# A change to a kernel

A Trainium2 kernel in raw Bass. Each change is traced through the code before it is run; then its result is given, and at the end why.

## The inputs

The reference program's inputs, by name, type and shape:

~~~text
x: float32 [64, 32, 256]
ctx_1024: float32 [64, 257, 256]
mask_BxS2_bf1: bool [64, 257]
L0_xattn_ln_x_g: float32 [256]
L0_xattn_ln_x_b: float32 [256]
L0_xattn_ln_l_g: float32 [256]
L0_xattn_ln_l_b: float32 [256]
L0_xattn_qn_g: float32 [64]
L0_xattn_kn_g: float32 [64]
L0_xattn_Wq: float32 [256, 1024]
L0_xattn_Wkv: float32 [256, 2048]
L0_xattn_Wout: float32 [1024, 256]
L0_xattn_bout: float32 [256]
L0_attn_Wq: float32 [256, 256]
L0_attn_Wk: float32 [256, 256]
L0_attn_Wv: float32 [256, 256]
L0_attn_Wo: float32 [256, 256]
L0_attn_qn_w: float32 [16]
L0_attn_kn_w: float32 [16]
L0_ffn_gate_w: float32 [256, 64]
L0_ffn_shared_gate_w: float32 [256, 1]
L0_ffn_shared_gate_up_w: float32 [256, 1024]
L0_ffn_shared_down_w: float32 [512, 256]
L0_ffn_expert_gate_up_w: float32 [64, 256, 256]
L0_ffn_expert_down_w: float32 [64, 128, 256]
L1_xattn_wq: float32 [256, 16, 64]
L1_xattn_wk: float32 [256, 16, 64]
L1_xattn_wv: float32 [256, 16, 64]
L1_xattn_wo: float32 [16, 64, 256]
L1_xattn_bo: float32 [256]
L1_attn_c_attn_w: float32 [768, 256]
L1_attn_c_attn_b: float32 [768]
L1_attn_q2l_w: float32 [32, 16]
L1_attn_q2l_b: float32 [32]
L1_attn_kv2l_w: float32 [32, 16]
L1_attn_kv2l_b: float32 [32]
L1_attn_l2o_w: float32 [16, 32]
L1_attn_l2o_b: float32 [16]
L1_attn_wqk_w: float32 [32, 32]
L1_attn_wqk_b: float32 [32]
L1_attn_cproj_w: float32 [256, 256]
L1_attn_cproj_b: float32 [256]
L1_ffn_weight: float32 [256, 256]
L1_ffn_aux_weight1: float32 [256, 256]
L1_ffn_aux_weight2: float32 [256, 256]
L1_ffn_bias: float32 [256]
~~~

## The kernel

This version passes the check below. Parts that the changes do not touch are left out, as marked.

~~~python
from collections import namedtuple
from contextlib import ExitStack, contextmanager
import numpy as np
import concourse.bass as bass
from concourse import mybir
F32 = mybir.dt.float32
BF16 = mybir.dt.bfloat16
U32 = mybir.dt.uint32
F32R = mybir.dt.float32r
U8 = mybir.dt.uint8
ALU = mybir.AluOpType
ACT = mybir.ActivationFunctionType
AX = mybir.AxisListType
P = 128
B, S, D = 64, 32, 256
NT = B * S // P
BT = P // S
FC = D // P
H, DH = 16, 64
# ... lines 20 to 27 left out
HC = H // BT
# ... lines 29 to 36 left out
class Kit:
    def __init__(self, nc, ctx, dram):
        self.nc, self.dram, self.used = nc, dram, []
        self.all = ctx.enter_context(nc.psum_tensor("banks", [P, 8, 512], F32))
        self.bank = [self.all[:, 2 * i:2 * i + 2, :] for i in range(4)]
        self.X = ctx.enter_context(nc.sbuf_tensor("residual", [P, NT, D], F32))
        self.ident = ctx.enter_context(nc.sbuf_tensor("ident", [P, P], F32))
# ... lines 44 to 57 left out
    def semaphore(self, name):
        self.used.append(self.nc.alloc_semaphore(name=name))
        return self.used[-1]
    def psum(self, i):
        return self.bank[i // 2][:, i % 2, :]
    def buffers(self, stack, **shapes):
        made = {}
        for name, (shape, dtype) in shapes.items():
            made[name] = stack.enter_context(self.nc.sbuf_tensor(f"{name}_{self.nc.next_id()}", shape, dtype))
        return named(made)
    def sems(self, stage, names):
        return named({n: self.semaphore(f"{stage}_{n}") for n in names.split()})
# ... lines 70 to 76 left out
def row_stats(nc, dve, rows, stats, mean_var, stats_done, aggr_done, base=0):
# ... lines 78 to 88 left out
        self.kit, self.nc = kit, kit.nc
# ... lines 90 to 103 left out
    def ready(self, dve, count=1):
        dve.wait_ge(self.s.rstd, count)
    def rows(self, out, n, rstd=None):
# ... lines 107 to 119 left out
def past(engine, sem, value):
    if not isinstance(value, int) or value > 0:
        engine.wait_ge(sem, value)
class KeyedFront:
    RB, QB, KEYS = 4, 4, 4
    ROWS = KF * P
    TAIL = S + LEFT
    NK = ROWS + TAIL
    def __init__(self, kit, stack, stage, weights):
        self.kit, self.weights = kit, weights
        ROWS, NK = self.ROWS, self.NK
        self.m = kit.buffers(
            stack, q=([P, self.QB, NP_, S], F32), kT=([P, 2, NP_, NK], F32), mask=([P, 2, NK], BF16), one=([P, P], BF16), tails=([P, 2, D], F32R),
            raw=([P, 2, KF, D], F32), stats=([P, KF, 6], F32), mv=([P, 2, KF, 2], F32), rstd=([P, 2, KF], F32), rows=([P, self.RB, KF, D], F32),
# ... lines 134 to 140 left out
    def raw(self, engine, n, j):
# ... lines 142 to 147 left out
    def stack(self, engine, n, j):
        d = self.kit.dram
        for at, rows in ((0, d.lat_hi_b[n]), (S, d.lat_lo_b[n]), (2 * S, d.lat_hi_b[n]), (PARTS * S, d.last_parts[n])):
            engine.dma_start(self.m.tails[at:at + rows.shape[0], j % 2, :].bitcast(F32), rows).then_inc(self.stack_in[j % 2], 16)
def keyed_vector(front, dve):
    kit, nc, m, s, wk = front.kit, front.kit.nc, front.m, front.s, front.weights.mk
    RB, KEYS, ROWS, NK = front.RB, front.KEYS, front.ROWS, front.NK
# ... lines 155 to 180 left out
    def keys(n, k, i, banks=key_bank):
# ... lines 182 to 191 left out
def keyed_pool(front, pool):
    kit, nc, m, s, wk = front.kit, front.kit.nc, front.m, front.s, front.weights.mk
    RB, KEYS, ROWS, NK = front.RB, front.KEYS, front.ROWS, front.NK
# ... lines 195 to 210 left out
def keyed_scalar(front, act):
    kit, nc, m, s, wk = front.kit, front.kit.nc, front.m, front.s, front.weights.mk
    RB, KEYS, ROWS, NK = front.RB, front.KEYS, front.ROWS, front.NK
# ... lines 214 to 237 left out
def keyed_tensor(front, pe):
    kit, nc, m, s, wk = front.kit, front.kit.nc, front.m, front.s, front.weights.mk
    RB, KEYS, ROWS, NK = front.RB, front.KEYS, front.ROWS, front.NK
# ... lines 241 to 250 left out
    def keys(n, k, i, banks=key_bank):
# ... lines 252 to 298 left out
def latent_queries(kit, cross, front, ahead):
    nc, d = kit.nc, kit.dram
    X = kit.X
# ... lines 302 to 306 left out
    with kit.stage() as st:
        m = kit.buffers(
            st, stats=([P, NT + 1, 6], F32), mv=([P, NT, 2], F32), r1=([P, NT], F32), var2=([P, NT], F32), r2=([P, NT], F32), r=([P, NT], F32),
# ... lines 310 to 313 left out
            qT=([P, 2, BT, NP_, S], F32), kT=([P, 2, BT, NP_, S], F32), last=([B, D], F32), mvl=([B, 1, 2], F32), rl=([B, 1], F32),
# ... lines 315 to 317 left out
        s = kit.sems("lat", "w_in wk_in last_in valid_in half set ident16 stats aggr eps r1 r1sq var2 r2 r gain cent ln_ready hi lo lnT_ps lnT k_ps k_sq k_copied kss "
                     "q_ps q_sq q_copied qss rq_scaled rq rk_scaled rk qh kh qT_ps qT_low qT_high kT_ps kT last_cent passed lastn last_hi last3 lastT_ps lastT kl_ps kl_sq "
                     "kl_copied kl_ss rkl_scaled rkl klh klT_ps klT masked mask_out last_out sel_in high split")
        x_in = kit.several("lat", "x_in", XP)
        ln_stored, qT_stored, kT_stored = kit.pair("lat", "ln_stored"), kit.pair("lat", "qT_stored"), kit.pair("lat", "kT_stored")
        def past(engine, sem, value):
            if not isinstance(value, int) or value > 0:
                engine.wait_ge(sem, value)
        with nc.Block(no_gpsimd_drain=True) as block:
# ... lines 327 to 380 left out
            def _(dve):
# ... lines 382 to 426 left out
                def scaled(rows, inverse, done):
                    nc.vector.tensor_tensor(rows.rearrange("p (h e) -> p h e", h=H), rows.rearrange("p (h e) -> p h e", h=H),
                                            inverse.unsqueeze(2).to_broadcast([rows.shape[0], H, DH]), ALU.mult).then_inc(done, 1)
                def queries(n, k):
                    dve.wait_ge(s.rq, n + 1)
                    dve.wait_ge(s.q_copied, n + 1)
                    scaled(m.q[:, k, :], m.rq[:, k, :], s.qh)
# ... lines 434 to 437 left out
                def queries_T(n, k, stores):
                    dve.wait_ge(qT_stored[k], stores * 16)
                    dve.wait_ge(s.qT_ps, n * 2 + 1)
                    nc.vector.tensor_scalar(m.qT[:, k, :, 0:HP, :], kit.psum(6).rearrange("p (a b t) -> p b a t", a=HP, b=BT), m.gain[:, 2:3], None, ALU.mult).then_inc(s.qT_low, 1)
# ... lines 442 to 591 left out
            def _(act):
# ... lines 593 to 614 left out
                def queries_T(n, k, stores):
                    act.wait_ge(qT_stored[k], stores * 16)
                    act.wait_ge(s.qT_ps, n * 2 + 2)
                    nc.scalar.activation(m.qT[:, k, :, HP:NP_, :], kit.psum(7).rearrange("p (a b t) -> p b a t", a=HP, b=BT), ACT.Identity, scale=m.gain[:, 2:3]).then_inc(s.qT_high, 1)
                def keys_T(n, k, stores):
                    act.wait_ge(kT_stored[k], stores * 16)
                    for i, bank in enumerate((1, 6)):
                        act.wait_ge(s.kT_ps, n * 2 + (i + 1))
                        nc.scalar.copy(m.kT[:, k, :, i * HP:(i + 1) * HP, :], kit.psum(bank).rearrange("p (a b t) -> p b a t", a=HP, b=BT)).then_inc(s.kT, 1)
# ... lines 624 to 681 left out
            def _(pe):
# ... lines 683 to 696 left out
                def queries(n, k):
                    pe.wait_ge(s.lnT, n + 1)
                    past(pe, s.q_copied, n)
                    product(m.lnT[:, k], P, 4, m.wq, s.q_ps)
# ... lines 701 to 707 left out
                def queries_T(n, k):
                    pe.wait_ge(s.qh, n + 1)
                    past(pe, s.kT, n * 2)
                    columns(m.q[:, k, 0:HP * P], 6, P, s.qT_ps)
                    past(pe, s.qT_high, n)
                    columns(m.q[:, k, HP * P:INNER], 7, P, s.qT_ps)
                def keys_T(n, k):
                    pe.wait_ge(s.kh, n + 1)
                    columns(m.key[:, k, 0:HP * P], 1, P, s.kT_ps)
                    pe.wait_ge(s.qT_low, n + 1)
                    columns(m.key[:, k, HP * P:INNER], 6, P, s.kT_ps)
# ... lines 719 to 787 left out
class CrossWeights:
    def __init__(self, kit, stack, stage, keyed):
        self.kit, self.keyed = kit, keyed
        self.m = kit.buffers(stack, wv=([P, FC, INNER], F32), wo=([P, NP_, D], F32), bo=([P, D], F32))
        if keyed:
            self.mk = kit.buffers(stack, wk_hi=([P, FC, INNER], F32R), wk_lo=([P, FC, INNER], F32R), sel=([P, 2, P], BF16),
                                  g_x=([P, D], F32), b_x=([P, D], F32), heads=([P, 2, S], F32))
            self.loaded, self.count = kit.semaphore(f"{stage}_loaded"), 16 * 6
        else:
            self.mp = kit.buffers(stack, wkT=([P, NP_, D], F32))
            self.first, self.first_count = kit.semaphore(f"{stage}_first"), 16 * 2
            self.loaded, self.count = kit.semaphore(f"{stage}_loaded"), 16 * 2
# ... lines 800 to 814 left out
def cross_keyed(kit, stage, weights, front, plain, after):
    nc, d = kit.nc, kit.dram
    X, wm, wk = kit.X, weights.m, weights.mk
    RB, QB, KEYS, ROWS, TAIL, NK = front.RB, front.QB, front.KEYS, front.ROWS, front.TAIL, front.NK
# ... lines 819 to 822 left out
    with kit.stage() as st:
        own = kit.buffers(
            st, oT=([P, NP_, GT], F32), mix=([P, FC, H, GT], F32), r_hi=([P, 2, KF, D], F32R), r_lo=([P, 2, KF, D], F32R),
            score=([P, HC, NK], F32), top=([P, HC], F32), ntop=([P, HC], F32), mass=([P, HC], F32), rmass=([P, HC], F32),
# ... lines 827 to 830 left out
        score, prob_bank, mix_bank = [kit.psum(i) for i in range(HC)], [kit.psum(i) for i in range(KF + 1)], [kit.psum(3), kit.psum(4)]
# ... lines 832 to 836 left out
        LAST = NG - 1
# ... lines 838 to 842 left out
        with nc.Block(no_gpsimd_drain=True) as block:
# ... lines 844 to 1040 left out
            def _(pe):
                f = keyed_tensor(front, pe)
                def scores(n, k, j, loads):
# ... lines 1044 to 1049 left out
                    for c in range(HC):
                        at = slice(c * S, c * S + 1)
# ... lines 1052 to 1104 left out
                def tile_heads(t):
                    done = LAST * GB + (t + 1) * (GB // 2)
# ... lines 1107 to 1168 left out
def cross_plain(kit, stage, kept, weights, plain, norm, turning, after):
    nc, d = kit.nc, kit.dram
    X, wm, wkT = kit.X, weights.m, weights.mp.wkT
    RB, TB = 4, 4
    HALF = HC // 2
    GN = GT // P
    with kit.memory() as st:
        with ExitStack() as before:
            rotary = RotaryProducts(kit, before, turning)
        m = kit.buffers(
            st, mix=([P, FC, H, GT], F32), qT=([P, NP_, GT], F32), qk=([P, FC, GB, H, S], F32),
# ... lines 1180 to 1190 left out
        score, spread = kit.bank[0:2], kit.bank[2]
        ALL = range(GN)
        def turn(g):
# ... lines 1194 to 1198 left out
        def past(engine, sem, value):
            if value > 0:
                engine.wait_ge(sem, value)
# ... lines 1202 to 1206 left out
        with nc.Block(no_gpsimd_drain=True) as block:
# ... lines 1208 to 1226 left out
            def _(dve):
# ... lines 1228 to 1247 left out
                def queries_T(u, i, tiles):
                    dve.wait_ge(s.q_ps, u * 4 + i)
                    nc.vector.tensor_scalar(m.qT[:, 2 * i - 2:2 * i, span(tiles)], kit.psum(7).rearrange("p (a t) -> p a t", a=2)[:, :, span(tiles)],
                                            DH ** -0.5, None, ALU.mult).then_inc(s.q_dve, 1)
# ... lines 1252 to 1265 left out
                def queries(g):
                    for i in range(1, H, 2):
                        dve.wait_ge(s.qk_ps, g * H + (i + 1))
                        nc.vector.tensor_copy(m.qk[:, :, :, i, :], kit.psum(i % 6).rearrange("p (f b q) -> p f b q", f=FC, b=GB)).then_inc(s.qk_dve, 1)
# ... lines 1270 to 1328 left out
            def _(pool):
# ... lines 1330 to 1339 left out
                def bias(g):
# ... lines 1341 to 1393 left out
            def _(act):
# ... lines 1395 to 1397 left out
                def queries_T(u, i, tiles):
                    act.wait_ge(s.q_ps, u * 4 + i)
                    nc.scalar.mul(m.qT[:, 2 * i - 2:2 * i, span(tiles)], kit.psum(6).rearrange("p (a t) -> p a t", a=2)[:, :, span(tiles)], DH ** -0.5).then_inc(s.q_act, 1)
# ... lines 1401 to 1413 left out
                def mixed(n, j):
                    for f, done in enumerate((s.mix0, s.mix1)):
                        act.wait_ge(s.mix_ps, n * FC + (f + 1))
                        nc.scalar.activation(m.mix[:, f, :, j * S:(j + 1) * S], kit.bank[3][:, f, :].rearrange("p (h q) -> p h q", h=H), ACT.Identity,
                                             bias=m.rowsT[:, n % TB, f, CTX - 1:CTX]).then_inc(done, 1)
                def queries(g):
                    for i in range(0, H, 2):
                        act.wait_ge(s.qk_ps, g * H + (i + 1))
                        nc.scalar.copy(m.qk[:, :, :, i, :], kit.psum(i % 6).rearrange("p (f b q) -> p f b q", f=FC, b=GB)).then_inc(s.qk_act, 1)
# ... lines 1423 to 1462 left out
            def _(pe):
# ... lines 1464 to 1472 left out
                def queries_T(u, i, tiles, n):
                    pe.wait_ge(s.xlT, u + 1)
                    past(pe, (s.mix0, s.mix1)[(i - 1) % 2], n)
                    if i > 2:
                        pe.wait_ge((s.q_act, s.q_dve)[(i - 1) % 2], u * 2 + 1)
                    elif i == 2:
                        past(pe, s.q_dve, u * 2)
                    for pr in (2 * i - 2, 2 * i - 1):
                        for f in range(FC):
                            mm = nc.tensor.matmul(kit.psum(7 - i % 2)[:, pr % 2 * GT + tiles.start * P:pr % 2 * GT + tiles.stop * P], plain.queries[:, f, pr * P:(pr + 1) * P],
                                                  m.xlT[:, f, span(tiles)], start=(f == 0), stop=(f == FC - 1), skip_group_check=True)
                    mm.then_inc(s.q_ps, 1)
# ... lines 1485 to 1517 left out
                def queries(g):
                    for pr in range(NP_):
                        if pr % 2 == 0:
                            pe.wait_ge((s.q_act, s.q_dve)[pr // 2 % 2], turn(g) * 2 + pr // 4 + 1)
                        for i in (2 * pr, 2 * pr + 1):
                            if i >= 6:
                                pe.wait_ge(s.qk_dve if i % 2 else s.qk_act, g * (H // 2) + (i // 2 - 2))
                            elif i >= 4:
                                past(pe, s.p_lo, (g * GB - 2) * KF + i - 3)
                            else:
                                past(pe, s.p, g * (GB * HC) + (i + 1 - HC))
                        for f in range(FC):
                            for half in range(2):
                                at = slice(half * DH, (half + 1) * DH)
                                mm = nc.tensor.matmul(kit.psum((2 * pr + half) % 6)[:, f * GT:(f + 1) * GT], wkT[at, pr, f * P:(f + 1) * P], m.qT[at, pr, :],
                                                      start=True, stop=True)
                                if f == FC - 1:
                                    mm.then_inc(s.qk_ps, 1)
                    pe.wait_ge(s.qk_act, (g + 1) * (H // 2))
                    pe.wait_ge(s.qk_dve, (g + 1) * (H // 2))
# ... lines 1538 to 1557 left out
                def step(g, j, n, inside, more):
                    if inside:
# ... lines 1560 to 1562 left out
                        if more and j == 6:
                            queries_T(turn(g + 1), 1, ALL, n)
                            queries_T(turn(g + 1), 2, ALL, n)
# ... lines 1566 to 1569 left out
                        if more and j == 5:
                            pe.wait_ge(s.xlT, turn(g + 1) + 1)
                        if more and j == 6:
                            pe.wait_ge(s.q_act, turn(g + 1) * 2 + 1)
                            pe.wait_ge(s.q_dve, turn(g + 1) * 2 + 1)
                        mix(n)
                    elif more:
                        queries_T(turn(g + 1), 3, ALL, n)
                        queries_T(turn(g + 1), 4, ALL, n)
                        queries(g + 1)
# ... lines 1580 to 1589 left out
                for tile in ALL:
                    rows_T(0, range(tile, tile + 1), 0)
                    for i in range(1, 5):
                        queries_T(tile, i, range(tile, tile + 1), 0)
                pe.wait_ge(rotary.s.ready, 3)
                pe.wait_ge(weights.first, weights.first_count)
                queries(0)
                scores(0, 0)
                scores(0, 1)
                pe.wait_ge(weights.loaded, weights.count)
                groups(step, project)
class PlainWeights:
# ... lines 1602 to 1612 stand in the diff
        m, d = self.m, self.kit.dram
        for i, w in enumerate((d.WqT, d.WkT0, d.WvT)):
            engine.dma_start(m.w[:, :, i * D:(i + 1) * D], w.rearrange("(f p) n -> p f n", p=P)).then_inc(self.loaded, 16)
# ... lines 1616 to 1622 stand in the diff
    rotary = True
    def __init__(self, kit, stack):
        self.kit = kit
        self.m = kit.buffers(
            stack, wo=([P, FC, D], F32), bo=([P, D], F32), cos=([P, 16], F32), sin=([P, 2, 16], F32), causal=([P, S], F32), wqk=([P, P], F32), wqkb=([P, 1], F32),
            w=([P, FC, QKV], F32), b=([P, QKV], BF16))
        self.zeroed, self.loaded, self.count = kit.semaphore("rotary_zeroed"), kit.semaphore("rotary_loaded"), 16 * (5 + 8)
    def zero(self, pool):
        self.kit.nc.gpsimd.memset(self.m.wqk[:], 0.0).then_inc(self.zeroed, 1)
        self.kit.nc.gpsimd.memset(self.m.b[:], 0.0).then_inc(self.zeroed, 1)
    def load(self, engine):
# ... lines 1634 to 1637 left out
        engine.wait_ge(self.zeroed, 2)
        for j in range(4):
            engine.dma_start(m.wqk[32 * j:32 * j + 32, 32 * j:32 * j + 32], d.wqkT).then_inc(self.loaded, 16)
            engine.dma_start(m.wqkb[32 * j:32 * j + 32, :], d.wqkb.unsqueeze(1)).then_inc(self.loaded, 16)
class RotaryProducts:
    def __init__(self, kit, stack, weights):
        self.kit, self.out = kit, weights
        self.m = kit.buffers(
            stack, cw=([P, 6, D], F32), cb=([P, 6], F32), rep=([P, 2, 32], F32), bd=([P, 2, 8, 32], F32), blk=([P, P], F32),
            kvr=([32, 8, 16], F32), lor=([32, 8, 16], F32), kvb=([32, 1], F32), qlb=([P, 32], F32), klb=([P, 32], F32), lob=([P, 16], F32),
            cbb=([P, 6, P], F32), bdv=([P, P], F32), kvbb=([32, P], F32), b=([P, QKV], F32), rest=([P, QKV], F32), high=([P, QKV], BF16), mid=([P, QKV], BF16))
        self.count = 16 * 11
        self.s = kit.sems("rotary_w", "loaded m2_ps bd bdv cbb out_ps out0 out1 ready high rest mid parts")
    def load(self, engine):
        m, d, s = self.m, self.kit.dram, self.s
        for src, dst in ((d.kvb.unsqueeze(1), m.kvb[:]), (d.kv2l.unsqueeze(1).to_broadcast([32, 8, 16]), m.kvr[:]), (d.l2oT.unsqueeze(1).to_broadcast([32, 8, 16]), m.lor[:]),
                         (d.blk, m.blk[:]), (d.cw.rearrange("(c p) n -> p c n", p=P), m.cw[:])):
            engine.dma_start(dst, src).then_inc(s.loaded, 16)
        for i, src in enumerate((d.q2lT, d.kv2lT)):
            engine.dma_start(m.rep[:, i], src.unsqueeze(0).to_broadcast([8, 16, 32])).then_inc(s.loaded, 16)
        for src, dst in ((d.cb, m.cb[:]), (d.q2lb.partition_broadcast(P), m.qlb[:]), (d.kvb.partition_broadcast(P), m.klb[:]), (d.l2ob.partition_broadcast(P), m.lob[:])):
            engine.dma_start(dst, src).then_inc(s.loaded, 16)
    def take(self, dve):
        nc, kit, m, s, w = self.kit.nc, self.kit, self.m, self.s, self.out.m.w
        dve.wait_ge(s.loaded, self.count)
        for i in range(2):
            nc.vector.tensor_tensor(m.bd[:, i], m.rep[:, i].unsqueeze(1).to_broadcast([P, 8, 32]), m.blk[:].rearrange("p (j e) -> p j e", e=16)[:, :, 0:1].to_broadcast([P, 8, 32]), ALU.mult).then_inc(s.bd, 1)
# ... lines 1665 to 1673 left out
        nc, kit, s, w = self.kit.nc, self.kit, self.s, self.out.m.w
# ... lines 1675 to 1679 left out
        nc, kit, m, s = self.kit.nc, self.kit, self.m, self.s
# ... lines 1681 to 1687 left out
    def high(self, act):
        nc, m, s, bias = self.kit.nc, self.m, self.s, self.out.m.b
# ... lines 1690 to 1698 left out
    def mid(self, act):
        nc, m, s, bias = self.kit.nc, self.m, self.s, self.out.m.b
        act.wait_ge(s.rest, 1)
        nc.scalar.copy(m.mid[:], m.rest[:]).then_inc(s.mid, 1)
        nc.scalar.copy(bias[32:33, :], m.rest[32:33, :]).then_inc(s.parts, 1)
    def low(self, dve):
        nc, m, s, bias = self.kit.nc, self.m, self.s, self.out.m.b
        dve.wait_ge(s.mid, 1)
        dve.wait_ge(s.rest, 1)
        dve.wait_ge(self.out.zeroed, 2)
        nc.vector.tensor_tensor(bias[64:65, :], m.rest[64:65, :], m.mid[64:65, :], ALU.subtract).then_inc(s.parts, 1)
    def products(self, pe):
        nc, kit, m, s = self.kit.nc, self.kit, self.m, self.s
# ... lines 1712 to 1733 left out
def self_attention(kit, stage, weights, norm, ahead, extra, after):
    nc = kit.nc
    X = kit.X
    rotary, wm = weights.rotary, weights.m
    LS = S ** -0.5
# ... lines 1739 to 1759 stand in the diff
            return h % BT * HC + h // BT
        def past(engine, sem, value):
            if value > 0:
                engine.wait_ge(sem, value)
        def steps(step):
            for n in range(-6, NT + 1):
                step(n, lambda i: 0 <= n + i < NT)
        with nc.Block(no_gpsimd_drain=True) as block:
# ... lines 1768 to 1771 left out
            def _(dve):
                norm.ready(dve, NG - 1)
                def rows(n):
                    past(dve, s.xlT_ps, n - 1)
                    norm.rows(m.xl[:, n % 2, :], n).then_inc(s.xl, 1)
                def key_sums(n):
                    dve.wait_ge(s.sq, n + 1)
# ... lines 1779 to 1805 stand in the diff
                    dve.wait_ge(s.top, n + 1)
                    past(dve, s.p, n)
                    nc.vector.tensor_tensor(m.score[:].rearrange("p (a c) k -> p a c k", a=BT), score,
                                            m.top[:].rearrange("p (a c) -> p a c", a=BT).unsqueeze(3).to_broadcast([P, BT, HC, S]), ALU.subtract).then_inc(s.shift, 1)
                def softmax(n):
# ... lines 1811 to 1815 left out
                    nc.vector.tensor_tensor(m.prob[:], m.prob[:], m.rmass[:].unsqueeze(2).to_broadcast([P, H, S]), ALU.mult).then_inc(s.prob, 1)
# ... lines 1817 to 1826 left out
                def step(n, has):
                    if n == -4:
                        constants()
                    if has(1):
                        shifted(n + 1)
                    if has(-1):
                        add(n - 1)
                    if has(1):
                        softmax(n + 1)
                    if has(6):
                        if n + 6 == NT - GN:
                            norm.ready(dve, NG)
# ... lines 1839 to 1844 stand in the diff
                        else:
                            key_sums(n + 4)
                    if n == -2:
                        for t in range(NT - GN, NT):
                            norm.tile(dve, t)
                def constants():
                    dve.wait_ge(weights.loaded, weights.count)
                    if rotary:
# ... lines 1853 to 1859 stand in the diff
                def inner(n):
                    if rotary:
                        pool.wait_ge(s.lat, n * 2 + 2)
                        past(pool, s.qk, n)
                        lat, turn = (x[:].rearrange("p h (i e) -> p h i e", e=2) for x in (r.lat, r.turn))
                        for e in range(2):
                            nc.gpsimd.tensor_tensor(turn[:, :, :, e], lat[:, :, :, 1 - e], wm.sin[:, e, :].unsqueeze(1).to_broadcast([P, 2 * H, 16]), ALU.mult).then_inc(s.turned, 1)
                    else:
                        pool.wait_ge(s.ss, n + 1)
                        past(pool, s.qk, n - 1)
                        inv_root(nc, pool, kit.neg_half[:, 0:2 * H], r.rss[:, n % 2, :], r.ss[:], 1.0 / 16, float(np.finfo(np.float32).eps), ALU.add, s.scaled, n + 1, s.rss)
                def bias(n):
                    pool.wait_ge(s.xl, n + 1)
                    nc.gpsimd.tensor_tensor(X[:, n, :], X[:, n, :], wm.bo[:], ALU.add).then_inc(s.biased, 1)
                def step(n, has):
                    if rotary and has(2):
                        bias(n + 2)
                    if has(4):
                        inner(n + 4)
                    if n == 0:
                        norm.root(pool, NT - GN, GN, NG - 1)
                    if has(-2) and n % GN == 1:
                        after.root(pool, n - 3, GN, (n - 3) // GN)
                if rotary:
                    nc.gpsimd.memset(r.one[:], 1.0).then_inc(s.one, 1)
# ... lines 1885 to 1895 stand in the diff
                def rows_T(n):
                    act.wait_ge(s.xlT_ps, n + 1)
                    past(act, s.qk_ps, (n - 1) * (2 if rotary else 1))
                    nc.scalar.copy(m.xlT[:, n % 2].rearrange("p f t -> p (f t)"), kit.psum(0)[:, 0:D]).then_inc(s.xlT, 1)
                def inner(n):
                    if rotary:
                        past(act, s.turned, n * 2)
                        for i in range(2):
                            act.wait_ge(s.qk_ps, n * 2 + i + 1)
                            if i == 1:
                                act.wait_ge(s.cosed, n * 2 + 1)
                            nc.scalar.copy(r.lat[:, i * H:(i + 1) * H, :], kit.psum(2 + i).rearrange("p (h l) -> p h l", h=H)).then_inc(s.lat, 1)
                    else:
                        act.wait_ge(s.qk_ps, n + 1)
                        past(act, s.ss, n)
                        nc.scalar.activation(r.sq[:], kit.psum(2), ACT.Square).then_inc(s.sq, 1)
                        past(act, s.qk, n - 1)
                        nc.scalar.copy(r.raw[:, n % 2], kit.psum(2)).then_inc(s.raw, 1)
# ... lines 1914 to 1944 stand in the diff
                    nc.scalar.activation(m.prob[:].rearrange("p h k -> p (h k)"), m.score[:].rearrange("p h k -> p (h k)"), ACT.Exp).then_inc(s.p, 1)
                def mix_T(n):
                    act.wait_ge(s.y_ps, n + 1)
# ... lines 1948 to 1965 stand in the diff
                    if extra is not None and n == -4:
                        extra.first_copy(act)
                    if extra is not None and n == -3:
                        extra.second_copy(act)
                steps(step)
            @block.tensor
            def _(pe):
                def rows_T(n):
                    pe.wait_ge(s.xl, n + 1)
                    past(pe, s.xlT, n)
                    for f in range(FC):
                        mm = nc.tensor.transpose(kit.psum(0)[:, f * P:(f + 1) * P], m.xl[:, n % 2, f * P:(f + 1) * P], kit.ident[:])
                    mm.then_inc(s.xlT_ps, 1)
                def product(out, n, columns, bias):
                    if rotary:
                        nc.tensor.matmul(out, r.one[:], wm.b[:, columns], start=True, stop=False)
                    for f in range(FC):
                        mm = nc.tensor.matmul(out, m.xlT[:, n % 2, f, :], w[:, f, columns], start=(f == 0 and not rotary), stop=(f == FC - 1))
                    return mm
                def values(n):
                    pe.wait_ge(s.xlT, n + 1)
                    past(pe, s.x_add, n - 4)
                    past(pe, s.v, n * 2)
# ... lines 1989 to 2023 stand in the diff
                            pe.wait_ge(s.masked, 1)
# ... lines 2025 to 2034 stand in the diff
                    pe.wait_ge(s.pT, n + 1)
                    if more:
                        pe.wait_ge(s.shift, n + 2)
                    for f in range(FC):
                        for i in range(2):
                            for a in range(BT):
                                for b in range(BT):
                                    rows, part, h = slice(b * S, (b + 1) * S), slice(a * S, (a + 1) * S), f * 2 * BT + 2 * a + i
                                    mm = nc.tensor.matmul(mixed[part, b, f, :], m.v[rows, n % VB, h, :], m.pT[rows, n % 2, place(h), :],
                                                          start=(i == 0), stop=(i == 1), skip_group_check=True)
                    mm.then_inc(s.y_ps, 1)
                def output(n):
                    pe.wait_ge(s.yT, n + 1)
                    pe.wait_ge(s.v, min(n + 5, NT) * 2)
                    past(pe, s.x_add, n)
                    for f in range(FC):
                        mm = nc.tensor.matmul(kit.psum(1)[:, 0:D], m.yT[:, f, :], wm.wo[:, f, :], start=(f == 0), stop=(f == FC - 1))
                    mm.then_inc(s.o_ps, 1)
# ... lines 2053 to 2060 stand in the diff
                        output(n - 1)
# ... lines 2062 to 2068 stand in the diff
                    if extra is not None and n == -4:
                        extra.first_product(pe)
                    if extra is not None and n == -3:
                        extra.second_product(pe)
                if rotary:
                    pe.wait_ge(s.one, 1)
                pe.wait_ge(weights.loaded, weights.count)
                steps(step)
class MapWeights:
    def __init__(self, kit, stack):
        self.kit = kit
        self.m = kit.buffers(stack, wT=([P, FC, D], F32), a1T=([P, FC, D], F32), a2=([P, FC, D], F32), b=([P, D], F32), a12=([P, FC, D], F32), w=([P, FC, D], F32))
        self.loaded, self.count = kit.semaphore("map_loaded"), 64
        self.a12_ps, self.a12, self.w_ps, self.w = (kit.semaphore(f"map_{n}") for n in ("a12_ps", "a12", "w_ps", "w"))
        self.bank = [kit.psum(6), kit.psum(7)]
# ... lines 2084 to 2088 left out
    def product(self, lhsT, rhs, bank, done):
# ... lines 2090 to 2092 left out
        mm.then_inc(done, 1)
# ... lines 2094 to 2105 left out
def tanh_map(kit, weights, norm):
    nc, d = kit.nc, kit.dram
    X = kit.X
    TB, AHEAD = 4, 3
    with kit.memory() as st:
        wm = weights.m
# ... lines 2112 to 2114 left out
        def past(engine, sem, value):
            if value > 0:
                engine.wait_ge(sem, value)
# ... lines 2118 to 2181 left out
E_, TOPK, CAP = 64, 8, 128
I_, IS = 128, 512
# ... lines 2184 to 2186 left out
class MixtureWeights:
    def __init__(self, kit, stack):
        self.kit = kit
        self.m = kit.buffers(stack, wg=([P, FC, E_ + 1], F32), sgu=([P, FC, 2 * IS], F32), sd=([P, IS // P, D], F32), before=([P, P], F32),
                             rank=([P, NT], F32), first=([P, E_], F32), anti=([P, P], F32))
        self.loaded, self.count = kit.semaphore("moe_loaded"), 112
# ... lines 2193 to 2198 left out
class ExpertWeights:
    def __init__(self, kit, stack):
        self.kit = kit
        m = kit.buffers(stack, wgu=([P, E_ // 2, FC, 2 * I_], F32), wd=([I_, E_ // 2, D], F32))
        self.wgu, self.wd = m
        self.loaded, self.count = kit.semaphore("experts_early"), 2 * 16 * (E_ // 2)
# ... lines 2205 to 2210 left out
        self.kit = kit
        self.m = kit.buffers(stack, flat=([P, EB * ROUTED], F32))
        self.rows = self.m.flat[:].rearrange("p (b c) -> p b c", b=EB)
# ... lines 2214 to 2223 left out
def route(kit, weights, norm, kept, early, routed):
    nc, d = kit.nc, kit.dram
    X = kit.X
    GN, GT_, ROUNDS = NT // 4, 4, CAP // 8
    HALF = GN // 2
# ... lines 2229 to 2231 left out
    with kit.stage() as st:
        wm = weights.m
        m = kit.buffers(
            st, ones=([P, P], BF16), before=([P, P], BF16), xlT=([P, FC, B * S], F32), logit=([P, NT, E_ + 1], F32), best=([P, NT, TOPK], F32),
            rest=([P, GT_, E_], F32), chosen=([P, NT, E_], BF16), keep=([P, GT_, E_], F32), place=([P, GT_, E_], F32), far=([P, E_], F32), spot=([P, GT_, TOPK], F32),
            key=([P, HALF, GT_, E_], F32), far_key=([P, HALF, GT_, 2, E_], F32), keyT=([P, HALF * GT_ * P], F32), order=([P, CAP], F32), orderT=([CAP, P], F32), token=([CAP, E_], F32),
# ... lines 2238 to 2243 left out
        with nc.Block(no_gpsimd_drain=True) as block:
# ... lines 2245 to 2257 left out
            def _(dve):
# ... lines 2259 to 2280 left out
                def put(g):
# ... lines 2282 to 2295 left out
                    key = m.key[:, g] if g < HALF else m.far_key[:, g - HALF, :, 1, :]
# ... lines 2297 to 2402 left out
            def _(act):
# ... lines 2404 to 2407 left out
                def keys_T(g):
                    use, part = RING["keys", g], slice(DH * (g // HALF), DH * (g // HALF) + E_)
                    act.wait_ge(s.ring_ps, use + 1)
                    nc.scalar.copy(m.keyT[part, (g % HALF) * GS:(g % HALF + 1) * GS], kit.psum(use % 2)[part, :]).then_inc(s.ring, 1)
# ... lines 2412 to 2450 left out
            def _(pe):
# ... lines 2452 to 2487 left out
                def keys_T(g):
                    use = RING["keys", g]
                    pe.wait_ge(s.key, g + 1)
                    pe.wait_ge(s.ring, use - 1)
                    for i in range(GT_):
                        if g < HALF:
                            mm = nc.tensor.transpose(kit.psum(use % 2)[0:E_, i * P:(i + 1) * P], m.key[:, g, i, :], kit.ident[:])
                        else:
                            mm = nc.tensor.transpose(kit.psum(use % 2)[:, i * P:(i + 1) * P], m.far_key[:, g - HALF, i].rearrange("p h e -> p (h e)"), kit.ident[:])
                    mm.then_inc(s.ring_ps, 1)
# ... lines 2498 to 2562 left out
def experts(kit, kept, weights, routed, plain):
    nc, d = kit.nc, kit.dram
    TURN = E_ // 2
    with kit.memory() as st:
        m = kit.buffers(
            st, rowsT=([P, 2, FC, CAP], F32), silu=([I_, 2, CAP], F32), hidT=([I_, 2, CAP], F32),
            out=([CAP, OB, D], F32), zero=([2, D], F32))
        s = kit.sems("exp", "zero zero_out rT_ps rT gu_ps silu hid y_ps out")
        rows, rows_in, stored = routed.rows, routed.rows_in, kit.several("exp", "stored", OB)
# ... lines 2572 to 2672 left out
        kit = Kit(nc, ctx, dram)
# ... lines 2674 to 2696 left out
def kernel(**inputs):
# ... lines 2698 to 2733 left out
    for i in ("hi", "lo"):
        lat = nc.dram_tensor(f"scratch_lat_{i}", (B * S, D), F32, kind="Internal").ap()
# ... lines 2736 to 2748 left out
~~~

## The check

Each version is built for the chip and then run in the instruction-level simulator with its race detector on. The run must end, and the outputs must be finite and agree with the reference within bounds. A version can fail by a data race, a semaphore race, a deadlock, NaN or inf, wrong values, a read of memory that it has not written, or a refusal by the build. The simulator fills memory that was never written with NaN and refuses most reads of bytes that still belong to an earlier tile.

## Change 1, to the kernel above

~~~diff
--- before.py
+++ after.py
@@ -1602,11 +1602,11 @@
     rotary = False
     def __init__(self, kit, stack, later, queries_in):
         self.kit, self.flat = kit, kit.buffers(later, flat=([P, FC * 4 * D], F32)).flat
-        gain = kit.buffers(stack, gain=([P, 2], F32)).gain
+        gain = kit.buffers(stack, gain=([P, 2, 2], F32)).gain
         cut = FC * 3 * D
         self.m = named({"w": self.flat[:, 0:cut].rearrange("p (f n) -> p f n", f=FC), "wo": self.flat[:, cut:].rearrange("p (f n) -> p f n", f=FC), "gain": gain})
         self.queries, self.queries_in = self.flat[:].rearrange("p (f n) -> p f n", f=FC), queries_in
-        self.zeroed, self.loaded, self.count = kit.semaphore("plain_zeroed"), kit.semaphore("plain_loaded"), 16 * (4 + 2 * BT)
+        self.zeroed, self.loaded, self.count = kit.semaphore("plain_zeroed"), kit.semaphore("plain_loaded"), 16 * (4 + 4 * BT)
     def zero(self, pool):
         self.kit.nc.gpsimd.memset(self.m.gain[:], 0.0).then_inc(self.zeroed, 1)
     def load(self, engine):
@@ -1616,7 +1616,9 @@
         engine.dma_start(m.wo[:], d.WoT.rearrange("(f p) n -> p f n", p=P)).then_inc(self.loaded, 16)
         for j in range(BT):
             for i, g in enumerate((d.qn_w, d.kn_w)):
-                engine.dma_start(m.gain[j * S:j * S + 16, i:i + 1], g.unsqueeze(1)).then_inc(self.loaded, 16)
+                for half in range(2):
+                    at = j * S + half * 16
+                    engine.dma_start(m.gain[at:at + 16, i, half:half + 1], g.unsqueeze(1)).then_inc(self.loaded, 16)
     def load_queries(self, engine):
         engine.dma_start(self.queries, self.kit.dram.wq1.rearrange("(f p) n -> p f n", p=P)).then_inc(self.queries_in, 16)
 class RotaryWeights:
@@ -1739,21 +1741,21 @@
     EV = D // H
     VB = 5
     QK = 1024 if rotary else 512
+    WIDTH, PARTS_Q = (2 * H * S, 1) if rotary else (2 * H * 16, 2)
     GN = GT // P
     with kit.stage() as st:
         m = kit.buffers(
-            st, xl=([P, 2, D], F32), xlT=([P, 2, FC, P], F32), qk=([P, 2, 2 * H, S], F32), v=([P, VB, H, S], F32), qT=([P, 2, HC, P], F32), kT=([P, 2, HC, P], F32),
+            st, xl=([P, 2, D], F32), xlT=([P, 2, FC, P], F32), qk=([P, 2, WIDTH], F32), v=([P, VB, H, S], F32), qkT=([P, 2, WIDTH], F32), qT=([P, 2, H * S], F32),
             score=([P, H, S], F32), top=([P, H], F32), prob=([P, H, S], F32), mass=([P, H], F32), rmass=([P, H], F32), pT=([P, 2, H, S], F32), yT=([P, FC, P], F32))
         if rotary:
             r = kit.buffers(st, one=([P, P], BF16), causal=([P, HC, S], BF16),
-                            lat=([P, 2 * H, S], F32), turn=([P, 2 * H, S], F32), qrT=([P, 512], F32), qb=([P, 1], F32))
+                            lat=([P, 2 * H, S], F32), turn=([P, 2 * H, S], F32), qb=([P, 1], F32))
             w = wm.w
         else:
-            r = kit.buffers(st, raw=([P, 2, 512], F32), sq=([P, 512], F32), ss=([P, 2 * H], F32), rss=([P, 2, 2 * H], F32), gain=([P, 1], F32))
+            r = kit.buffers(st, raw=([P, 2, 512], F32), sq=([P, 512], F32), ss=([P, 2 * H], F32), rss=([P, 2, 2 * H], F32), gain=([P, 2], F32))
             w = wm.w
-        s = kit.sems(stage, "zero one masked gain qb xl xlT_ps xlT qk_ps v_ps sq raw v ss scaled rss lat cosed turned qk qT_ps kT_ps qrT qrT_ps qT kT s_ps "
+        s = kit.sems(stage, "zero one masked gain qb xl xlT_ps xlT qk_ps v_ps sq raw v ss scaled rss lat cosed turned qk qkT qrT_ps qT s_ps "
                      "top shift p mass rmass prob pT y_ps yT o_ps biased x_add passed")
-        first_v, first_qk, all_v, all_qk = (1, 0, 2, 0) if rotary else (1, 2, 3, 4)
         score = kit.all[:, 4:8, 0:P].rearrange("p a (c k) -> p a c k", c=HC)
         mixed = kit.all[:, 4:8, P:P + FC * S].rearrange("p b (f q) -> p b f q", f=FC)
         def place(h):
@@ -1779,27 +1781,29 @@
                     past(dve, s.rss, n)
                     nc.vector.tensor_reduce(r.ss[:], r.sq[:].rearrange("p (h e) -> p h e", e=16), AX.X, ALU.add).then_inc(s.ss, 1)
                 def cosines(n):
-                    past(dve, s.kT_ps, n - 1)
+                    past(dve, s.qkT, n - 1)
                     for done, i in ((0, 1), (1, 0)):
                         dve.wait_ge(s.qk_ps, n * 2 + i + 1)
                         if done:
                             dve.wait_ge(s.lat, n * 2 + 1)
-                        nc.vector.tensor_tensor(m.qk[:, n % 2, i * H:(i + 1) * H, :].rearrange("p h (i e) -> p h i e", e=2),
+                        nc.vector.tensor_tensor(m.qk[:, n % 2, i * H * S:(i + 1) * H * S].rearrange("p (h i e) -> p h i e", h=H, e=2),
                                                 kit.psum(2 + i).rearrange("p (h i e) -> p h i e", h=H, e=2),
                                                 wm.cos[:].unsqueeze(1).unsqueeze(3).to_broadcast([P, H, 16, 2]), ALU.mult).then_inc(s.cosed, 1)
                 def queries_keys(n):
                     if rotary:
                         dve.wait_ge(s.cosed, n * 2 + 2)
                         dve.wait_ge(s.turned, n * 2 + 2)
-                        nc.vector.tensor_tensor(m.qk[:, n % 2], m.qk[:, n % 2], r.turn[:], ALU.add).then_inc(s.qk, 1)
+                        nc.vector.tensor_tensor(m.qk[:, n % 2], m.qk[:, n % 2], r.turn[:].rearrange("p h l -> p (h l)"), ALU.add).then_inc(s.qk, 1)
                     else:
-                        if n < 2:
-                            dve.wait_ge(s.zero, (first_qk, all_qk)[n])
                         dve.wait_ge(s.raw, n + 1)
                         dve.wait_ge(s.rss, n + 1)
-                        past(dve, s.kT_ps, n - 1)
-                        nc.vector.tensor_tensor(m.qk[:, n % 2, :, 0:16], r.raw[:, n % 2].rearrange("p (h e) -> p h e", e=16),
+                        past(dve, s.qkT, n - 1)
+                        nc.vector.tensor_tensor(m.qk[:, n % 2].rearrange("p (h e) -> p h e", e=16), r.raw[:, n % 2].rearrange("p (h e) -> p h e", e=16),
                                                 r.rss[:, n % 2].unsqueeze(2).to_broadcast([P, 2 * H, 16]), ALU.mult).then_inc(s.qk, 1)
+                def queries_keys_T(n):
+                    dve.wait_ge(s.qk, n + 1)
+                    past(dve, s.s_ps, n - 1)
+                    nc.vector.transpose(m.qkT[:, n % 2], m.qk[:, n % 2]).then_inc(s.qkT, 1)
                 def shifted(n):
                     dve.wait_ge(s.s_ps, n + 1)
                     nc.vector.tensor_reduce(m.top[:].rearrange("p (a c) -> p a c", a=BT), score, AX.X, ALU.max).then_inc(s.top, 1)
@@ -1839,6 +1843,7 @@
                         rows(n + 6)
                     if has(3):
                         queries_keys(n + 3)
+                        queries_keys_T(n + 3)
                     if has(4):
                         if rotary:
                             cosines(n + 4)
@@ -1853,7 +1858,7 @@
                         nc.vector.tensor_scalar(r.qb[:], wm.wqkb[:], LS, None, ALU.mult).then_inc(s.qb, 1)
                         nc.vector.tensor_copy(r.causal[:], wm.causal[:].unsqueeze(1).to_broadcast([P, HC, S])).then_inc(s.masked, 1)
                     else:
-                        nc.vector.scalar_tensor_tensor(r.gain[:], wm.gain[:, 0:1], 16 ** -0.5, wm.gain[:, 1:2], ALU.mult, ALU.mult).then_inc(s.gain, 1)
+                        nc.vector.scalar_tensor_tensor(r.gain[:], wm.gain[:, 0], 16 ** -0.5, wm.gain[:, 1], ALU.mult, ALU.mult).then_inc(s.gain, 1)
                 steps(step)
             @block.gpsimd
             def _(pool):
@@ -1885,11 +1890,7 @@
                     pool.wait_ge(weights.loaded, weights.count)
                 pool.wait_ge(s.xl, 2)
                 nc.gpsimd.memset(m.v[:, 0], 0.0).then_inc(s.zero, 1)
-                if not rotary:
-                    nc.gpsimd.memset(m.qk[:, 0], 0.0).then_inc(s.zero, 1)
                 nc.gpsimd.memset(m.v[:, 1:VB], 0.0).then_inc(s.zero, 1)
-                if not rotary:
-                    nc.gpsimd.memset(m.qk[:, 1], 0.0).then_inc(s.zero, 1)
                 steps(step)
             @block.scalar
             def _(act):
@@ -1914,31 +1915,23 @@
                 def values(n):
                     act.wait_ge(s.v_ps, n + 1)
                     if n < 2:
-                        act.wait_ge(s.zero, (first_v, all_v)[n])
+                        act.wait_ge(s.zero, n + 1)
                     past(act, s.y_ps, n - VB + 1)
                     src = kit.psum(1)[:, D:2 * D].rearrange("p (a i e) -> p a i e", i=2, e=EV)
                     dst = m.v[:, n % VB].rearrange("p (a i) l -> p a i l", i=2)
                     for i in range(2):
                         nc.scalar.copy(dst[:, :, i, i * EV:(i + 1) * EV], src[:, :, i, :]).then_inc(s.v, 1)
-                def queries_T(n):
-                    act.wait_ge(s.qT_ps, n + 1)
+                def queries(n):
+                    if n == 0:
+                        act.wait_ge(s.qb if rotary else s.gain, 1)
+                    past(act, s.s_ps, n - 1)
                     if rotary:
-                        past(act, s.qrT_ps, n)
-                        nc.scalar.copy(r.qrT[:], kit.psum(2)).then_inc(s.qrT, 1)
+                        act.wait_ge(s.qrT_ps, n + 1)
+                        nc.scalar.activation(m.qT[:, n % 2], kit.psum(2), ACT.Identity, bias=r.qb[:], scale=LS).then_inc(s.qT, 1)
                     else:
-                        act.wait_ge(s.gain, 1)
-                        past(act, s.s_ps, n - 1)
-                        nc.scalar.activation(m.qT[:, n % 2].rearrange("p c t -> p (c t)"), kit.psum(2), ACT.Identity, scale=r.gain[:]).then_inc(s.qT, 1)
-                def keys_T(n):
-                    act.wait_ge(s.kT_ps, n + 1)
-                    past(act, s.s_ps, n - 1)
-                    nc.scalar.copy(m.kT[:, n % 2].rearrange("p c t -> p (c t)"), kit.psum(3)).then_inc(s.kT, 1)
-                def latent_T(n):
-                    act.wait_ge(s.qrT_ps, n + 1)
-                    if n == 0:
-                        act.wait_ge(s.qb, 1)
-                    past(act, s.s_ps, n - 1)
-                    nc.scalar.activation(m.qT[:, n % 2].rearrange("p c t -> p (c t)"), kit.psum(2), ACT.Identity, bias=r.qb[:], scale=LS).then_inc(s.qT, 1)
+                        act.wait_ge(s.qkT, n + 1)
+                        for half in range(2):
+                            nc.scalar.activation(m.qT[:, n % 2, half * D:(half + 1) * D], m.qkT[:, n % 2, 0:D], ACT.Identity, scale=r.gain[:, half:half + 1]).then_inc(s.qT, 1)
                 def exps(n):
                     act.wait_ge(s.shift, n + 1)
                     past(act, s.pT, n)
@@ -1948,18 +1941,16 @@
                     past(act, s.o_ps, n)
                     nc.scalar.copy(m.yT[:].rearrange("p f (b q) -> p b f q", b=BT), mixed).then_inc(s.yT, 1)
                 def step(n, has):
-                    if has(2):
-                        queries_T(n + 2)
+                    if not rotary and has(2):
+                        queries(n + 2)
                     if has(1):
                         exps(n + 1)
-                    if has(2):
-                        keys_T(n + 2)
                     if has(5):
                         rows_T(n + 5)
                     if has(0):
                         mix_T(n)
                     if rotary and has(2):
-                        latent_T(n + 2)
+                        queries(n + 2)
                     if has(4):
                         values(n + 4)
                         inner(n + 4)
@@ -1989,35 +1980,32 @@
                     product(kit.psum(1)[:, D:2 * D], n, slice(QK, QK + D), rotary).then_inc(s.v_ps, 1)
                 def project(n):
                     pe.wait_ge(s.xlT, n + 1)
-                    past(pe, s.qT, n - 1)
-                    past(pe, s.kT, n - 1)
                     if rotary:
+                        past(pe, s.qT, n - 1)
                         past(pe, s.lat, n * 2)
                         past(pe, s.cosed, n * 2)
                     else:
                         past(pe, s.raw, n)
                     for i in range(QK // 512):
                         product(kit.psum(2 + i), n, slice(i * 512, (i + 1) * 512), rotary).then_inc(s.qk_ps, 1)
-                def queries_keys_T(n, more):
-                    pe.wait_ge(s.qk, n + 1)
+                def latent_T(n, more):
+                    pe.wait_ge(s.qkT, n + 1)
                     if more:
-                        if rotary:
-                            pe.wait_ge(s.lat, n * 2 + 4)
-                            pe.wait_ge(s.cosed, n * 2 + 4)
-                        else:
-                            pe.wait_ge(s.raw, n + 2)
-                    for i, done in enumerate((s.qT_ps, s.kT_ps)):
-                        for c in range(HC):
-                            mm = nc.tensor.transpose(kit.psum(2 + i)[:, c * P:(c + 1) * P], m.qk[:, n % 2, (i * HC + c) * BT:(i * HC + c + 1) * BT, :].rearrange("p h l -> p (h l)"), kit.ident[:])
-                        mm.then_inc(done, 1)
-                def latent_T(n):
-                    pe.wait_ge(s.qrT, n + 1)
-                    nc.tensor.matmul(kit.psum(2), wm.wqk[:], r.qrT[:], start=True, stop=True).then_inc(s.qrT_ps, 1)
+                        pe.wait_ge(s.lat, n * 2 + 4)
+                        pe.wait_ge(s.cosed, n * 2 + 4)
+                    nc.tensor.matmul(kit.psum(2), wm.wqk[:], m.qkT[:, n % 2, 0:H * S], start=True, stop=True).then_inc(s.qrT_ps, 1)
+                def query(h):
+                    at = h * S if rotary else h % 2 * D + h // 2 * S
+                    return slice(at, at + S)
+                def key(h):
+                    at = H * S + h * S if rotary else D + h // 2 * S
+                    return slice(at, at + S)
                 def scores(n):
                     if n == 0 and extra is not None:
                         pe.wait_ge(extra.w, 1)
-                    pe.wait_ge(s.qT, n + 1)
-                    pe.wait_ge(s.kT, n + 1)
+                    pe.wait_ge(s.qT, (n + 1) * PARTS_Q)
+                    pe.wait_ge(s.qkT, n + 1)
+                    past(pe, s.shift, n)
                     past(pe, s.yT, n - 1)
                     if rotary:
                         if n == 0:
@@ -2025,10 +2013,11 @@
                         for a in range(BT):
                             nc.tensor.matmul(kit.all[:, 4 + a, 0:P], kit.ident16[:], r.causal[:].rearrange("p c k -> p (c k)"), start=True, stop=False, skip_group_check=True)
                     for c in range(HC):
-                        for b in range(BT):
-                            for a in range(BT):
-                                rows, tokens = slice(a * S, (a + 1) * S), slice(b * S, (b + 1) * S)
-                                mm = nc.tensor.matmul(score[tokens, a, c, :], m.qT[rows, n % 2, c, tokens], m.kT[rows, n % 2, c, tokens],
+                        for i in range(BT):
+                            for b in range(BT):
+                                a, tokens = (i + b) % BT, slice(b * S, (b + 1) * S)
+                                h = c * BT + a
+                                mm = nc.tensor.matmul(score[tokens, a, c, :], m.qT[tokens, n % 2, query(h)], m.qkT[tokens, n % 2, key(h)],
                                                       start=not rotary, stop=True, skip_group_check=True)
                     mm.then_inc(s.s_ps, 1)
                 def mix(n, more):
@@ -2053,8 +2042,6 @@
                 def step(n, has):
                     if has(1):
                         scores(n + 1)
-                    if has(2):
-                        queries_keys_T(n + 2, has(3))
                     if has(5):
                         rows_T(n + 5)
                     if has(-1):
@@ -2062,7 +2049,7 @@
                     if has(0):
                         mix(n, has(1))
                     if rotary and has(2):
-                        latent_T(n + 2)
+                        latent_T(n + 2, has(3))
                     if has(4):
                         values(n + 4)
                         project(n + 4)
~~~

### Trace

1. The diff, hunk by hunk.
- PlainWeights: `gain` becomes `[P, 2, 2]`, `count` becomes `16 * (4 + 4 * BT)`.
- `load`: two gain DMAs per (j, i), one per `half`.
- Buffers: `qk` flat `[P, 2, WIDTH]`, new `qkT`, `qT` `[P, 2, H * S]`, `kT` and `qrT` gone, `r.gain` `[P, 2]`; semaphore `qkT` added, five removed.
- VectorE: `cosines` and `queries_keys` wait on `qkT`; new `queries_keys_T` with `nc.vector.transpose`, called at `n + 3`.
- `constants`: gain product over two columns.
- Pool: the `m.qk` memsets go.
- ScalarE: `values` waits `zero >= n + 1`; `queries` replaces three copies.
- TensorE: `project` loses waits, the PE transposes go, `latent_T` reads `qkT` into bank 2, `scores` has new operands, a new loop order and `past(pe, s.shift, n)`; `step` changes accordingly.

2. Constants. BT = 4, H = 16, HC = 4, S = 32, D = 256, NT = 16. WIDTH is 1024 for rotary, 512 for plain.

3. Gain count. 3 weight DMAs, 1 for `wo`, and 4·2·2 = 16 gain DMAs give 20·16, equal to `16 * (4 + 16)`. Half 0 fills rows 32j to 32j+15 of column 0, half 1 rows 32j+16 to 32j+31 of column 1; `zero` memsets the whole tile. `r.gain[p, half]` is therefore q·k/4 on that half's rows and 0 elsewhere. All three operands are `[P, 2]` and start at partition 0.

4. Meaning of the transpose. The Trainium skill, VectorE: DVE Perf Modes, states that this engine transposes 32×32 blocks independently, SBUF to SBUF. So `qkT[32b + e, 32j + t] = qk[32b + t, 32j + e]`, for batch b and token t. Shapes `[128, 512]` and `[128, 1024]` in fp32 divide by 32. The lines `dve.wait_ge(s.qk, n + 1)` and `past(dve, s.s_ps, n - 1)` order it behind its own producer and behind `scores(n - 2)`. ScalarE `queries(n - 2)` and `latent_T(n - 2)` also read that slot; both feed `s.qT`, which `scores(n - 2)` waits for.

5. Plain indices. Block j holds heads 2j (e 0 to 15) and 2j+1 (e 16 to 31). Queries fill columns 0 to 255, keys 256 to 511. For h = 5: `query` starts at 256 + 64 = 320, the half-1 copy of block 2; `key` starts at 256 + 64 = 320, key block 2. The gain zeroes head 4's rows, so only head 5 contracts. `queries_keys` now writes all 512 columns, so the removed memsets leave nothing unwritten. `s.qT` gets 2 per tile, matching `(n + 1) * PARTS_Q`.

6. Rotary indices. Head h's query is block h, its key block 16 + h. `wqk` is block-diagonal with the same `wqkT` four times and `wqkb` repeats per block, so the product over partitions (b, l) gives the same values as over (head, l). `score[tokens, a, c]` still holds head c·4 + a, and `place(h) = a·HC + c` agrees.

7. Zero semaphore. Two increments remain: 1 after `m.v[:, 0]`, 2 after the rest. `values(0)` waits 1, `values(1)` waits 2, later tiles follow on that queue.

8. Waits removed with the TensorE `queries_keys_T`: `s.qk`, and `lat`/`cosed` or `raw` for the next tile. `latent_T` takes over the rotary pair: is bank 2 free? At step n it writes for tile n+2, after `lat >= 2(n+3)+2` and `cosed` likewise, so `project(n+3)` is evacuated. The earlier read by `queries(n+1)` is covered by `scores(n+1)` waiting on `s.qT` in the same step. `project(n+4)` waits `qT >= n+3`, which is `queries(n+2)`. For tile 15, `more` is false, and `latent_T(14)` already waited for 32. In the plain case bank 2 has only `project` and `inner`, closed by `past(pe, s.raw, n)`.

9. Did `scores(n)` lose its order behind `shifted(n - 1)`? The new `past(pe, s.shift, n)` restores it, and `past(pe, s.yT, n - 1)` covers `mix_T`. The `m.qk` slot has both writer and reader on VectorE, with `past(dve, s.qkT, n - 1)`. Pool's `past(pool, s.qk, ...)` waits are untouched.

10. Deadlock? VectorE step n waits `s_ps >= n+2` in `shifted` and again in the transpose of tile n+3. `scores(n+1)` needs `qT(n+1)` from ScalarE step n-1, which needs `qkT(n+1)` from VectorE step n-2, or in the rotary case `latent_T(n+1)` from TensorE step n-1. That needs `lat(n+2)` and `cosed(n+2)` from step n-2. At n = -3 the transpose of tile 0 has `past(..., -1)`. Every dependency points to an earlier or already issued step.

11. Row tiles and banks in `scores`. The Trainium skill, PSUM — Partial Sum Buffer, quotes that different row tiles may not access one bank at the same time, and measures the collision per bank × quadrant. Before, the row tile was a and the bank 4 + a, so each bank saw one row tile only. Now operands and output both start at partition 32b, so the row tile is b, the bank is 4 + (i + b) % 4 and the quadrant is b. For c = 0: i = 0 gives (row tile, bank) = (0,4), (1,5), (2,6), (3,7); i = 1 gives (0,5), (1,6), (2,7), (3,4). Bank 4 is written by row tile 0 as matmul 0 and by row tile 3 as matmul 7; bank 5 by row tile 1 as matmul 1 and by row tile 0 as matmul 4. No wait stands between them.

12. Does queue order close that? The Trainium skill, TensorE: Matmul & The Clock Gate, states that matmuls start and end in program order but that different row groups run concurrently, starting about 4 ns apart. Matmul 4 reuses row group 0 behind matmul 0, yet nothing printed makes it follow the end of matmul 1. The two writes go to different quadrants, partitions 32 to 63 and 0 to 31, and each bank × quadrant has exactly one row tile. The measured collision needs the same quadrant; the quoted rule names the whole bank. The rotation keeps the four consecutive matmuls of one i apart, but not matmuls 1 and 4. In `mix`, the bank index equals the row tile b, so every bank keeps one row tile there.

13. Accumulation bits. Rotary: the causal matmul clears each bank, sets columns 0 to 127, and the score matmuls add once per element. Plain: each has `start=True` and nothing accumulates. Space: rotary `qkT` 8 KiB replaces `kT` 4 KiB and `qrT` 2 KiB; growth is small.

14. Weighing. Values, counts and waits close. The riskiest access is the score write of steps 11 and 12, where four row tiles share a bank unsynchronised. The line `score[tokens, a, c, :]` confines row tile b to quadrant b, the unit in which the collision is measured, so no two tiles meet. A race report is possible under the bank-wide reading; a refusal of the wide transpose ranks lower. The forecast is a pass.

Verdict before the run: it passes the check (chance of passing: 66 in 100).

### Result

The version passed the check. It also gave the right result on a Trainium2 chip.

## Why change 1 passed

A near version failed with a data race:

~~~text
PsumBankConflict: PSUM bank conflict (core 0): DVE READ(banks) and the earlier PE WRITE(banks) both use PSUM bank 4, partitions 0-31, and nothing orders them: the earlier instruction is PE instruction #8281 and engine DVE is only synchronized with PE instructions through #8226.
Prior Instruction I-24249 :  PE Matmult out=[dt.float32@banks_set+2144:[[4096, 32], [1, 32]]] in=[dt.float32@qkT_23023_set+960:[[1024, 32], [1, 32]], dt.float32@qT_23024_set+704:[[1024, 32], [1, 32]]] start_tensor_calc=True stop_tensor_calc=True tile_size=(32, 32) tile_position=(0, 0) 
[cut]
~~~

From that version to this one:

~~~diff
--- before.py
+++ after.py
@@ -2006,4 +2006,5 @@
                     pe.wait_ge(s.qT, (n + 1) * PARTS_Q)
                     pe.wait_ge(s.qkT, n + 1)
+                    past(pe, s.shift, n)
                     past(pe, s.yT, n - 1)
                     if rotary:
~~~

The weak place is the reuse of PSUM banks 4 to 7: `scores(n)` overwrites `score` while VectorE `shifted(n - 1)` may still read it. `past(pe, s.shift, n)` orders the two.

The message names the write. `banks_set+2144` is 4·512 + 96: bank 4, c = 3, a = 0, so h = 12. The `qkT` pitch of 1024 means WIDTH 512, the plain stage. Offsets 960 = 512 + 448 and 704 = 512 + 192 are `key(12)` and `query(12)` in slot 1, an odd tile.

By the code that tile is 1. From tile 2 on, the earlier `mix(n - 2)` already waits `s.shift` to n. Before tile 1 no `mix` has run, and `past(pe, s.yT, n - 1)` waits for nothing. The read is likely one of the two in `shifted(0)`.

The old kernel was protected by `pe.wait_ge(s.kT, n + 1)`: ScalarE ran `keys_T(1)` behind `exps(0)`, which waits on `s.shift`. The change removes `s.kT`, and plain `queries(1)` comes before `exps(0)`. Rotary `queries(1)` still follows it.

The rule is from the Trainium skill, PSUM — Partial Sum Buffer: two engines must not access one bank × quadrant at once. The message agrees: bank 4, partitions 0-31. The near version on a chip: not run.

The trace in hindsight. Step 9 decided it, naming `past(pe, s.shift, n)`, but without finding that plain tile 1 alone needs it. Step 8's list of lost waits omits `pe.wait_ge(s.kT, n + 1)`, the old protection. Step 14 ranked the shared-bank row tiles riskiest; the near version broke on the `shifted` read instead.

Step 1 is false in "five removed": four go, `qT_ps`, `kT_ps`, `qrT` and `kT`.

The build accepted the wide `nc.vector.transpose`. The checker raised no conflict for row tiles in different quadrants of one bank, and the chip run gave the right result, although the skill's quoted rule names the whole bank.

To carry over. When a change removes a semaphore that a PSUM writer waited on, list what that wait also implied through the signalling engine's earlier waits, and check each bank's previous reader again, above all on the first trips, where later pipeline stages have not yet run.
